# A change to a kernel

A Trainium2 kernel in raw Bass. Each change is traced through the code before it is run; then its result is given, and at the end why.

## The inputs

From the reference program:

~~~python
kernel_name = 'mk_lm_tower_d2_tok_ids512_r4_3ffe05'
~~~

The reference program's inputs, by name, type and shape:

~~~text
x: int32 [4, 1024]
itok_BS_2_50255: int32 [4, 1024]
L0_tok_weight: float32 [50257, 128]
L0_attn_A: float32 [64, 64]
L0_attn_Bm: float32 [64, 128]
L0_attn_C: float32 [128, 64]
L0_attn_gamma: float32 [128]
L0_attn_beta: float32 [128]
L0_ffn_gfc1_w: float32 [128, 128]
L0_ffn_gfc1_b: float32 [128]
L0_ffn_gfc2_w: float32 [8, 128]
L0_ffn_gfc2_b: float32 [8]
L0_ffn_W1: float32 [512, 128]
L0_ffn_b1: float32 [512]
L0_ffn_W2: float32 [128, 512]
L0_ffn_b2: float32 [128]
L0_ffn_ln_g: float32 [128]
L0_ffn_ln_b: float32 [128]
L0_ffn_tv_W1: float32 [8, 512, 128]
L0_ffn_tv_b1: float32 [8, 512]
L0_ffn_tv_W2: float32 [8, 128, 512]
L0_ffn_tv_b2: float32 [8, 128]
L0_ffn_tv_ln_g: float32 [8, 128]
L0_ffn_tv_ln_b: float32 [8, 128]
L1_attn_Wqk: float32 [128, 256]
L1_attn_bqk: float32 [256]
L1_attn_lepe_w: float32 [128, 1, 3]
L1_attn_lepe_b: float32 [128]
L1_ffn_ln1_g: float32 [128]
L1_ffn_ln1_b: float32 [128]
L1_ffn_wq: float32 [128, 128]
L1_ffn_wk: float32 [128, 128]
L1_ffn_wv: float32 [128, 128]
L1_ffn_wo: float32 [128, 128]
L1_ffn_ln2_g: float32 [128]
L1_ffn_ln2_b: float32 [128]
L1_ffn_wr: float32 [128, 64]
L1_ffn_w1: float32 [64, 128, 512]
L1_ffn_b1: float32 [64, 512]
L1_ffn_w2: float32 [64, 512, 128]
L1_ffn_b2: float32 [64, 128]
~~~

## The kernel

This version passes the check below. Parts that the changes do not touch are left out, as marked.

~~~python
from contextlib import ExitStack
import numpy as np
import concourse.bass as bass
from concourse import mybir
F32 = mybir.dt.float32
BF16 = mybir.dt.bfloat16
I32 = mybir.dt.int32
U32 = mybir.dt.uint32
ALU = mybir.AluOpType
ACT = mybir.ActivationFunctionType
AXX = mybir.AxisListType.X
P = 128
B, S, H = 4, 1024, 128
T = B * S
NT = T // P
TB = S // P
GT = 4
NG = NT // GT
GC = GT * P
EPS = 1e-5
RSQRT_MAGIC = 1597463007.0
D_STATE = 64
CHUNK = 16
NC = S // CHUNK
CLAMP = 1e6
FLT_MAX = 3.4028234e38
FFN = 512
NE0 = 8
NM = FFN // P
NH, DH = 8, 16
E1 = 64
CAP = 2 * (T * 2 // E1)
HALVES = CAP // P
ROW = H + 2
class Chain:
    def __init__(self, eng, sem):
        self.eng, self.sem, self.n = eng, sem, 0
    def step(self, ins):
        self.n += 1
        ins.then_inc(self.sem, 1)
        return ins
    def wait(self):
        self.eng.wait_ge(self.sem, self.n)
    def do(self, ins):
        self.step(ins)
        self.wait()
class Norm:
    def __init__(self, stage, tag, src, xn, banks, copy_out, ident, again=None):
# ... lines 49 to 58 left out
        self.stats_ready = stage.sem(f"{tag}_stats_ready")
        self.xn_ready = stage.sem(f"{tag}_xn_ready")
        self.turned = stage.sem(f"{tag}_turned")
        self.x_t_ready = stage.sem(f"{tag}_x_t_ready")
# ... lines 63 to 88 left out
    def rsqrt(self, dve, chain, r, var, sq):
        chain.do(dve.tensor_scalar(r.bitcast(I32), var.bitcast(I32), -0.5, RSQRT_MAGIC, ALU.mult, ALU.add))
        for _ in range(3):
            chain.do(dve.tensor_tensor(sq, r, r, ALU.mult))
            chain.do(dve.scalar_tensor_tensor(sq, sq, -0.5, var, ALU.mult, ALU.mult))
            chain.do(dve.scalar_tensor_tensor(r, sq, 1.5, r, ALU.add, ALU.mult))
    def act_apply(self, act, g):
        act.wait_ge(self.stats_ready, g + 1)
        for n in range(GT * g, GT * g + GT):
            last = act.activation(self.xn(n), self.src(n), ACT.Identity,
                                  bias=self.shift[:, n:n + 1], scale=self.rstd[:, n:n + 1])
        if self.again is not None:
            if g >= 2:
                act.wait_ge(self.turned, g - 1)
            for n in range(GT * g, GT * g + GT):
                last = act.activation(self.again(n), self.src(n), ACT.Identity,
                                      bias=self.shift2[:, n:n + 1], scale=self.rstd2[:, n:n + 1])
        last.then_inc(self.xn_ready, 1)
    def pe(self, pe, g):
        pe.wait_ge(self.xn_ready, g + 1)
        if g >= 2:
            pe.wait_ge(self.x_t_ready, g - 1)
        bank = self.banks[g % 2]
        for j in range(GT):
            last = pe.transpose(bank[:, j * P:(j + 1) * P], (self.again or self.xn)(GT * g + j), self.ident[:])
        last.then_inc(self.turned, 1)
    def act_copy(self, act, g):
        act.wait_ge(self.turned, g + 1)
        self.copy_out(act, g, self.banks[g % 2]).then_inc(self.x_t_ready, 1)
def tile_of(t):
    return lambda n: t[:, n, :]
class Stage:
    def __init__(self, nc, k, tag, recycle=False):
        self.nc, self.tag, self.ctx, self.recycle, self.sems = nc, tag, ExitStack(), recycle, []
    def __enter__(self):
        self.ctx.__enter__()
        return self
    def __exit__(self, *exc):
        if self.recycle and exc[0] is None:
            self.nc.clear_and_free_semaphores(self.sems)
            self.nc.all_engine_barrier()
        return self.ctx.__exit__(*exc)
    def sb(self, name, shape, dt):
        return self.ctx.enter_context(self.nc.sbuf_tensor(self.tag + name, shape, dt))
    def sem(self, name):
        self.sems.append(self.nc.alloc_semaphore(name=self.tag + name))
        return self.sems[-1]
def embed_and_scan(nc, d, k):
    hres = k.hres
    with Stage(nc, k, "scan_", recycle=True) as st:
        sb, sem = st.sb, st.sem
# ... lines 140 to 172 left out
        pool_chain, h1_ready = sem("pool_chain"), sem("h1_ready")
        norm = Norm(st, "n0", tile_of(hres), tile_of(e1), [k.ps[0], k.ps[1]],
                    lambda act, g, bank: act.activation(x_t[:, g * GC:(g + 1) * GC], bank[:], ACT.Copy), k.ident)
        norm2 = Norm(st, "n1", tile_of(gel), tile_of(yn), None, None, None)
        def at_pos(t, i, s):
            half = T // 2
            return t[:, s * half:(s + 1) * half].rearrange("c (m i) -> c i m", i=CHUNK)[:, i, :]
        with nc.Block() as block:
            @block.sync
            def _(sp):
                sp.dma_start(ids[:], d["ids"]).then_inc(ids_in, 16)
                for dst, src in ((k.ident[:], d["ident"]), (bm_t[:], d["bm_t"]), (c_t[:], d["c_t"]),
                                 (q_pow[:, 0, :], d["a_t"]), (p_pow[:, 0, :], d["a"]),
                                 (gamma[:], d["gamma_b"]), (beta[:], d["beta_b"])):
                    sp.dma_start(dst, src).then_inc(small_in, 16)
# ... lines 188 to 209 left out
            def _(dve):
# ... lines 211 to 226 left out
                for g in range(NG):
                    dve.wait_ge(gathered[g], 16 * 2 * GT)
                    for n in range(GT * g, GT * g + GT):
                        chain.step(dve.scalar_tensor_tensor(hres[:, n, :], e2[:, n, :], differ[:, n:n + 1],
                                                            e1[:, n, :], ALU.mult, ALU.add))
                    chain.wait()
# ... lines 233 to 256 left out
                def stats(g):
                    if g % 2 == 0:
                        dve.wait_ge(y_kept, g + 2)
                    norm2.dve(dve, chain, g)
                def scale(g):
                    dve.wait_ge(norm2.xn_ready, g + 1)
                    if g >= 2:
                        dve.wait_ge(guarded, 3 * (g - 1))
                    dve.tensor_tensor(ya[:, g % 2, :].rearrange("p (n c) -> p n c", c=H),
                                      yn[:, GT * g:GT * g + GT, :], gamma4, ALU.mult).then_inc(scaled, 1)
                def guard(g):
                    s = g % 2
                    dve.wait_ge(guarded, 3 * (g + 1))
                    chain.do(dve.tensor_tensor(known[:, s, :], yb[:, s, :], yb[:, s, :], ALU.is_equal))
                    chain.do(dve.copy_predicated(yd[:, s, :], known[:, s, :].bitcast(U32), yc[:, s, :]))
                    chain.do(dve.copy_predicated(yd[:, s, :], finite[:, s, :].bitcast(U32), yb[:, s, :]))
                    hv = hres[:, GT * g:GT * g + GT, :]
                    dve.tensor_tensor(hv, hv, yd[:, s, :].rearrange("p (n c) -> p n c", c=H), ALU.add).then_inc(h1_ready, 1)
                for g in range(NG + 2):
                    if g < NG:
# ... lines 277 to 293 left out
                def gelu(g):
                    act.wait_ge(y_done, g + 1)
                    act.activation(gel[:, GT * g:GT * g + GT, :].rearrange("p n c -> p (n c)"), k.ps[4 + g % 4][:],
                                   ACT.Gelu).then_inc(y_kept, 1)
# ... lines 298 to 353 left out
def task_ffn(nc, d, k):
    hres = k.hres
    R = P // NE0
    G1, G2 = FFN // R, H // R
    K9 = NE0 + 1
    with Stage(nc, k, "ffn_") as st:
# ... lines 360 to 399 left out
        lnb_added, h2_ready = sem("lnb_added"), sem("h2_ready")
        norm = Norm(st, "n0", tile_of(hres), tile_of(xn), [k.ps[0], k.ps[1]],
                    lambda act, g, bank: act.activation(x_t[:, g * GC:(g + 1) * GC], bank[:], ACT.Copy), k.ident)
        res = lambda n: k.ps[4 + n // GT % 4][:, n % GT * P:(n % GT + 1) * P]
# ... lines 404 to 408 left out
        with nc.Block() as block:
            @block.sync
            def _(sp):
                for dst, src in gate_loads:
                    sp.dma_start(dst, d[src]).then_inc(gate_in, 16)
                for dst, src in merge_loads:
                    sp.dma_start(dst, d[src]).then_inc(merge_in, 16)
            @block.gpsimd
            def _(pool):
                lnb4 = ln_gb[:, None, H:2 * H].to_broadcast([P, GT, H])
                pool.wait_ge(bias_kept, 2)
                for g in range(NG):
                    pool.wait_ge(norm.xn_ready, g + 1)
                    hv = hres[:, GT * g:GT * g + GT, :]
                    pool.tensor_tensor(hv, hv, lnb4, ALU.add).then_inc(lnb_added, 1)
            @block.vector
            def _(dve):
# ... lines 426 to 463 left out
                def hidden(u):
                    for m in (2, 3):
                        dve.wait_ge(hid_done, NM * u + m + 1)
                        if u >= 2:
                            dve.wait_ge(res_done, u - 1)
                        dve.tensor_scalar(hid[:, u % 2, m, :], k.ps[m][:], b1m[:, m, u // 2:u // 2 + 1], 0.0,
                                          ALU.add, ALU.max).then_inc(hid_dve, 1)
                def finish(g):
                    dve.wait_ge(norm2.xn_ready, g + 1)
                    rv = rn[:, GT * g:GT * g + GT, :]
                    hv = hres[:, GT * g:GT * g + GT, :]
                    chain.do(dve.tensor_tensor(rv, rv, lng4, ALU.mult))
                    dve.wait_ge(lnb_added, g + 1)
                    dve.tensor_tensor(hv, hv, rv, ALU.add).then_inc(h2_ready, 1)
                for u in range(NG):
                    hidden(u)
# ... lines 480 to 491 left out
                def gate(g):
                    act.wait_ge(gate_done, g + 1)
                    if g >= 2:
                        act.wait_ge(gate_summed, g - 1)
                    act.activation(gate_out[:, g % 2, :], k.ps[2 + g % 2][:], ACT.Relu, bias=gfc1_b[:, 0:1],
                                   accum_out=sums[:, g:g + 1]).then_inc(gate_summed, 1)
# ... lines 498 to 506 left out
                def hidden(u):
                    for m in (0, 1):
                        act.wait_ge(hid_done, NM * u + m + 1)
                        if u >= 2:
                            act.wait_ge(res_done, u - 1)
                        act.activation(hid[:, u % 2, m, :], k.ps[m][:], ACT.Relu,
                                       bias=b1m[:, m, u // 2:u // 2 + 1]).then_inc(hid_act, 1)
# ... lines 514 to 520 left out
            def _(pe):
                def gate(g):
                    pe.wait_ge(norm.x_t_ready, g + 1)
                    if g >= 2:
                        pe.wait_ge(gate_summed, g - 1)
                    pe.matmul(k.ps[2 + g % 2][:], gfc1_t[:], x_t[:, g * GC:(g + 1) * GC], start=True,
                              stop=True).then_inc(gate_done, 1)
# ... lines 528 to 550 left out
                pe.wait_ge(merge_kept, 2)
                for m in range(NM):
                    pe.matmul(k.ps[0][:, m * B:(m + 1) * B], tv_b1[:, m * P:(m + 1) * P], g9[:], start=True, stop=True)
                pe.matmul(k.ps[1][:, 0:2 * H], merge_w[:], tv_ln[:], start=True, stop=True).then_inc(bias_done, 1)
                pe.wait_ge(merge_kept, 8)
                pe.wait_ge(bias_kept, 2)
                def hidden(u):
                    for m in range(NM):
                        if u >= 1:
                            pe.wait_ge((hid_act, hid_dve)[m // 2], 2 * (u - 1) + m % 2 + 1)
                        pe.matmul(k.ps[m][:], w1m[:, u // 2, m * P:(m + 1) * P], x_t[:, u * GC:(u + 1) * GC],
                                  start=True, stop=True).then_inc(hid_done, 1)
                def product(u):
                    pe.wait_ge(hid_act, 2 * (u + 1))
                    pe.wait_ge(hid_dve, 2 * (u + 1))
                    if u >= 4:
                        pe.wait_ge(norm2.xn_ready, u - 3)
                    for j in range(GT):
                        n = GT * u + j
                        pe.matmul(res(n), x_t[:, n * P:(n + 1) * P], k.ident[:], start=True, stop=False)
                        pe.matmul(res(n), g9_wide[:, u // 2, :], tv_b2[:], start=False, stop=False)
                        for m in range(NM):
                            last = pe.matmul(res(n), hid[:, u % 2, m, j * P:(j + 1) * P], w2m[:, m, u // 2, :],
                                             start=False, stop=(m == NM - 1))
                    last.then_inc(res_done, 1)
                for u in range(NG + 1):
                    if u < NG:
                        hidden(u)
                    if u >= 1:
                        product(u - 1)
def linear_attention(nc, d, k):
    hres = k.hres
    BT = 2 * GC
    with Stage(nc, k, "lin_", recycle=True) as st:
        sb, sem = st.sb, st.sem
        xn = sb("xn", [P, NT, H], F32)
        x_t = sb("x_t", [P, B, S + 2], F32)
        w_qk = sb("w_qk", [P, 2 * H], F32)
        b_q = sb("b_q", [P, 1], F32)
        b_k = sb("b_k", [1, H], F32)
        ones = sb("ones", [P, P], F32)
        cos_tok, sin_tok = sb("cos_tok", [P, TB, H], F32), sb("sin_tok", [P, TB, H], F32)
        cos_feat, sin_feat = sb("cos_feat", [P, S], F32), sb("sin_feat", [P, S], F32)
        rot, rot_t = sb("rot", [P, P], F32), sb("rot_t", [P, P], F32)
        head_mask = sb("head_mask", [P, P], F32)
        head_cols = sb("head_cols", [P, NH], F32)
        lepe_w = sb("lepe_w", [P, 3], F32)
        lepe_diag = sb("lepe_diag", [P, 3, P], F32)
        lepe_b = sb("lepe_b", [P, H], F32)
        ex = sb("ex", [P, 4, GC], F32)
        rl = sb("rl", [P, 4, GC], F32)
        kk = sb("kk", [P, 2, TB, H], F32)
        k_cos, k_sin = sb("k_cos", [P, 2, TB, H], F32), sb("k_sin", [P, 2, TB, H], F32)
        qq = sb("qq", [P, 2, BT], F32)
        q_cos, q_sin = sb("q_cos", [P, 2, BT], F32), sb("q_sin", [P, 2, BT], F32)
        k_sum = sb("k_sum", [P, 2, H], F32)
        m2 = sb("m2", [P, H], F32)
        kv, kv_rot = sb("kv", [P, H], F32), sb("kv_rot", [P, H], F32)
        k_mean = sb("k_mean", [P, 1], F32)
        k_cols = sb("k_cols", [P, NH], F32)
        z = sb("z", [P, GT * NH], F32)
        mixed = sb("mixed", [P, GC], F32)
        loaded = sem("loaded")
        dve_chain, pool_chain = sem("dve_chain"), sem("pool_chain")
        pads_ready, lepe_ready, lepe_b_added = sem("pads_ready"), sem("lepe_ready"), sem("lepe_b_added")
        proj_done, elu_parts, elu_ready = sem("proj_done"), sem("elu_parts"), sem("elu_ready")
        cos_ready, sin_ready, ksum_ready = sem("cos_ready"), sem("sin_ready"), sem("ksum_ready")
        m_done, m2_kept, kv_done, kv_kept = sem("m_done"), sem("m2_kept"), sem("kv_done"), sem("kv_kept")
        kv_rot_done, kv_rot_kept = sem("kv_rot_done"), sem("kv_rot_kept")
        out_done, num_used, h3_ready = sem("out_done"), sem("num_used"), sem("h3_ready")
        def copy_out(act, g, bank):
            at = 1 + g % 2 * GC
            return act.activation(x_t[:, g // 2, at:at + GC], bank[:], ACT.Copy)
        norm = Norm(st, "n0", tile_of(hres), tile_of(xn), [k.ps[0], k.ps[1]], copy_out, k.ident)
        loads = ((w_qk[:], "w_qk"), (b_q[:], "b_q"), (b_k[:], "b_k"), (ones[:], "ones"), (cos_tok[:], "cos_tok"),
                 (sin_tok[:], "sin_tok"), (cos_feat[:], "cos_feat"), (sin_feat[:], "sin_feat"), (rot[:], "rot"),
                 (rot_t[:], "rot_t"), (head_mask[:], "head_mask"), (head_cols[:], "head_cols"),
                 (lepe_w[:], "lepe_w"), (lepe_b[:], "lepe_b"))
        UNITS = 4
        def tok(t, b, h):
            return t[:, b % 2, GT * h:GT * h + GT, :].rearrange("p n c -> p (n c)")
        with nc.Block() as block:
            @block.sync
            def _(sp):
                for dst, src in loads:
                    sp.dma_start(dst, d[src]).then_inc(loaded, 16)
                zeros_out(sp, k)
            @block.gpsimd
            def _(pool):
                pool.memset(k.xa[:], 0.0).then_inc(k.zeroed, 1)
                for b in range(B):
                    pool.memset(x_t[:, b, 0:1], 0.0).then_inc(pads_ready, 1)
                    pool.memset(x_t[:, b, S + 1:S + 2], 0.0).then_inc(pads_ready, 1)
                pool.wait_ge(loaded, 16 * len(loads))
                lepe_b4 = lepe_b[:, None, :].to_broadcast([P, GT, H])
                for g in range(NG):
                    pool.wait_ge(norm.xn_ready, g + 1)
                    hv = hres[:, GT * g:GT * g + GT, :]
                    pool.tensor_tensor(hv, hv, lepe_b4, ALU.add).then_inc(lepe_b_added, 1)
                for b in range(B):
                    for u in range(UNITS):
                        h = u % 2
                        pool.wait_ge(elu_ready, UNITS * b + u + 1)
                        if u < 2:
                            if b >= 2:
                                pool.wait_ge(m_done, b - 1)
                            pool.tensor_tensor(tok(k_sin, b, h), tok(kk, b, h),
                                               sin_tok[:, GT * h:GT * h + GT, :].rearrange("p n c -> p (n c)"),
                                               ALU.mult).then_inc(sin_ready, 1)
                        else:
                            if b >= 2:
                                pool.wait_ge(out_done, 2 * (b - 1))
                            cols = slice(h * GC, (h + 1) * GC)
                            pool.tensor_tensor(q_sin[:, b % 2, cols], qq[:, b % 2, cols], sin_feat[:, cols],
                                               ALU.mult).then_inc(sin_ready, 1)
            @block.vector
            def _(dve):
                chain = Chain(dve, dve_chain)
                norm.dve(dve, chain, 0)
                norm.dve(dve, chain, 2)
                dve.wait_ge(loaded, 16 * len(loads))
                for j in range(3):
                    dve.tensor_scalar(lepe_diag[:, j, :], k.ident[:], lepe_w[:, j:j + 1], None,
                                      ALU.mult).then_inc(lepe_ready, 1)
                def elus(b):
                    for u in range(UNITS):
                        h, n = u % 2, UNITS * b + u
                        dve.wait_ge(elu_parts, 2 * (n + 1))
                        if b >= 2:
                            dve.wait_ge(m_done if u < 2 else out_done, b - 1 if u < 2 else 2 * (b - 1))
                            dve.wait_ge(sin_ready, UNITS * (b - 2) + u + 1)
                        v = tok(kk, b, h) if u < 2 else qq[:, b % 2, h * GC:(h + 1) * GC]
                        dve.scalar_tensor_tensor(v, ex[:, n % 4, :], 1.0, rl[:, n % 4, :], ALU.min,
                                                 ALU.add).then_inc(elu_ready, 1)
                        dve.wait_ge(elu_ready, n + 1)
                        if u < 2:
                            dve.tensor_tensor(tok(k_cos, b, h), v,
                                              cos_tok[:, GT * h:GT * h + GT, :].rearrange("p n c -> p (n c)"),
                                              ALU.mult).then_inc(cos_ready, 1)
                        else:
                            cols = slice(h * GC, (h + 1) * GC)
                            dve.tensor_tensor(q_cos[:, b % 2, cols], v, cos_feat[:, cols],
                                              ALU.mult).then_inc(cos_ready, 1)
                    if b >= 2:
                        dve.wait_ge(kv_done, b - 1)
                    dve.tensor_reduce(k_sum[:, b % 2, :], kk[:, b % 2].rearrange("p n c -> p c n"), AXX,
                                      ALU.add).then_inc(ksum_ready, 1)
                def matrices(b):
                    dve.wait_ge(m_done, b + 1)
                    dve.tensor_copy(m2[:], k.ps[5][:, 0:H]).then_inc(m2_kept, 1)
                    chain.do(dve.tensor_copy(k_mean[:], k.ps[5][:, 2 * H:2 * H + 1]))
                    if b:
                        dve.wait_ge(out_done, 2 * b)
                    chain.step(dve.tensor_scalar(k_cols[:], head_cols[:], k_mean[:, 0:1], None, ALU.mult))
                    dve.wait_ge(kv_done, b + 1)
                    chain.do(dve.tensor_tensor(kv[:], k.ps[4][:, 0:H], head_mask[:], ALU.mult))
                    dve.sem_inc(kv_kept, 1)
                    dve.wait_ge(kv_rot_done, b + 1)
                    dve.tensor_copy(kv_rot[:], k.ps[5][:, H:2 * H]).then_inc(kv_rot_kept, 1)
                def outputs(g):
                    dve.wait_ge(out_done, g + 1)
                    chain.do(dve.tensor_scalar(z[:], k.ps[4][:, P:P + GT * NH], 1e-6, None, ALU.add))
                    chain.do(dve.reciprocal(z[:], z[:]))
                    chain.do(dve.tensor_tensor(mixed[:].rearrange("p (m e) -> p m e", e=DH),
                                               k.ps[6][:].rearrange("p (m e) -> p m e", e=DH),
                                               z[:, :, None].to_broadcast([P, GT * NH, DH]), ALU.mult))
                    dve.sem_inc(num_used, 1)
                    dve.wait_ge(lepe_b_added, g + 1)
                    hv = hres[:, GT * g:GT * g + GT, :].rearrange("p n c -> p (n c)")
                    chain.do(dve.tensor_tensor(hv, hv, mixed[:], ALU.add))
                    dve.tensor_tensor(hv, hv, k.ps[7][:], ALU.add).then_inc(h3_ready, 1)
                for b in range(B + 1):
                    if b + 2 < B:
                        norm.dve(dve, chain, 2 * (b + 2))
                    if b < B:
                        elus(b)
                    if b >= 1:
                        matrices(b - 1)
                        outputs(2 * b - 2)
                        outputs(2 * b - 1)
                dve.wait_ge(h3_ready, NG)
            @block.scalar
            def _(act):
                for g in (0, 1):
                    norm.act_apply(act, g)
                for g in (0, 1):
                    norm.act_copy(act, g)
                act.wait_ge(loaded, 16 * len(loads))
                for n in range(UNITS * B):
                    u = n % UNITS
                    if u == 0:
                        for g in range(n // 2 + 2, min(n // 2 + 4, NG)):
                            norm.act_apply(act, g)
                    act.wait_ge(proj_done, n + 1)
                    if n >= 4:
                        act.wait_ge(elu_ready, n - 3)
                    bias = 0.0 if u < 2 else b_q[:, 0:1]
                    act.activation(ex[:, n % 4, :], k.ps[2 + u % 2][:], ACT.Exp, bias=bias).then_inc(elu_parts, 1)
                    act.activation(rl[:, n % 4, :], k.ps[2 + u % 2][:], ACT.Relu, bias=bias).then_inc(elu_parts, 1)
                    if u == UNITS - 1:
                        for g in range(n // UNITS * 2 + 2, min(n // UNITS * 2 + 4, NG)):
                            norm.act_copy(act, g)
            @block.tensor
            def _(pe):
                for g in (0, 1):
                    norm.pe(pe, g)
                pe.wait_ge(loaded, 16 * len(loads))
                pe.wait_ge(pads_ready, 2 * B)
                pe.wait_ge(lepe_ready, 3)
                def project(b):
                    pe.wait_ge(norm.x_t_ready, 2 * b + 2)
                    for u in range(UNITS):
                        h = u % 2
                        if UNITS * b + u >= 2:
                            pe.wait_ge(elu_parts, 2 * (UNITS * b + u - 1))
                        bank = k.ps[2 + u % 2]
                        if u < 2:
                            for j in range(GT):
                                at = 1 + (GT * h + j) * P
                                out = bank[:, j * P:(j + 1) * P]
                                pe.matmul(out, ones[0:1, :], b_k[:], start=True, stop=False)
                                last = pe.matmul(out, x_t[:, b, at:at + P], w_qk[:, H:2 * H], start=False, stop=True)
                        else:
                            last = pe.matmul(bank[:], w_qk[:, 0:H], x_t[:, b, 1 + h * GC:1 + (h + 1) * GC],
                                             start=True, stop=True)
                        last.then_inc(proj_done, 1)
                def matrices(b):
                    pe.wait_ge(cos_ready, UNITS * b + 2)
                    pe.wait_ge(sin_ready, UNITS * b + 2)
                    pe.wait_ge(ksum_ready, b + 1)
                    if b:
                        pe.wait_ge(num_used, 2 * b)
                    for part, bank in ((k_cos, k.ps[4]), (k_sin, k.ps[5])):
                        for n in range(TB):
                            pe.matmul(bank[:, 0:H], part[:, b % 2, n, :], xn[:, TB * b + n, :], start=(n == 0),
                                      stop=(n == TB - 1 and part is k_sin))
                    pe.matmul(k.ps[5][:, 2 * H:2 * H + 1], k_sum[:, b % 2, :], ones[:, 0:1], start=True,
                              stop=True).then_inc(m_done, 1)
                    pe.wait_ge(m2_kept, b + 1)
                    pe.matmul(k.ps[4][:, 0:H], rot_t[:], m2[:], start=False, stop=True).then_inc(kv_done, 1)
                    pe.wait_ge(kv_kept, b + 1)
                    pe.matmul(k.ps[5][:, H:2 * H], rot[:], kv[:], start=True, stop=True).then_inc(kv_rot_done, 1)
                    pe.wait_ge(kv_rot_kept, b + 1)
                def outputs(g):
                    b, h = g // 2, g % 2
                    pe.wait_ge(cos_ready, UNITS * b + 4)
                    pe.wait_ge(sin_ready, UNITS * b + 4)
                    if g:
                        pe.wait_ge(num_used, g)
                    for j in range(GT):
                        cols = slice(h * GC + j * P, h * GC + (j + 1) * P)
                        pe.matmul(k.ps[4][:, P + j * NH:P + (j + 1) * NH], qq[:, b % 2, cols], k_cols[:], start=True, stop=True)
                        num = k.ps[6][:, j * P:(j + 1) * P]
                        pe.matmul(num, q_cos[:, b % 2, cols], kv[:], start=True, stop=False)
                        pe.matmul(num, q_sin[:, b % 2, cols], kv_rot[:], start=False, stop=True)
                    if g:
                        pe.wait_ge(h3_ready, g)
                    for j in range(GT):
                        cols = slice(h * GC + j * P, h * GC + (j + 1) * P)
                        for t in range(3):
                            last = pe.matmul(k.ps[7][:, j * P:(j + 1) * P], x_t[:, b, cols.start + t:cols.stop + t],
                                             lepe_diag[:, t, :], start=(t == 0), stop=(t == 2))
                    last.then_inc(out_done, 1)
                for b in range(B + 1):
                    if b < B:
                        project(b)
                    for g in range(2 * b + 2, min(2 * b + 4, NG)):
                        norm.pe(pe, g)
                    if b >= 1:
                        matrices(b - 1)
                        outputs(2 * b - 2)
                        outputs(2 * b - 1)
def softmax_attention(nc, d, k):
    hres = k.hres
    HG = 4
    UNITS = B * NH // HG
    STEPS = 2 * (TB // 2) * HG
    MAXES = HG * TB * 2
    AHEAD = MAXES + 12
    Q_TERMS, K_TERMS = (0, 0, 0, 1, 1, 2), (0, 1, 2, 0, 1, 0)
    ROWS = len(Q_TERMS) * DH
    SLOTS, P_SLOTS = 3, 8
    LAST = UNITS * STEPS
    GROUPS = LAST // HG
    terms_dram = nc.dram_tensor("terms_dram", (2, B, 3, H, S), BF16).ap()
    max_dram = nc.dram_tensor("max_dram", (UNITS, 3, HG, S), BF16).ap()
    with Stage(nc, k, "att_") as st:
        sb, sem = st.sb, st.sem
        xa = k.xa
        x1 = sb("x1", [P, 2, GT, H], F32)
        x_t = sb("x_t", [P, T], F32)
        att = x_t[:].rearrange("p (n c) -> p n c", c=H)
        w_q, w_k, w_v, w_o = (sb(n, [P, H], F32) for n in ("w_q", "w_k", "w_v", "w_o"))
        ln_g, ln_b = sb("ln_g", [P, 1], F32), sb("ln_b", [P, 1], F32)
        ident16 = sb("ident16", [P, P], BF16)
        vv = sb("vv", [P, NT, NH, 2 * DH], F32)
        terms = sb("terms", [P, 4, 3, GC], BF16)
        rest = sb("rest", [P, 4, GC], F32)
        q6 = sb("q6", [P, SLOTS, HG, S], BF16)
        k6 = sb("k6", [P, SLOTS, HG, S], BF16)
        probs = sb("probs", [P, P_SLOTS, 2 * GC], F32)
        maxes = sb("maxes", [P, 2, MAXES], F32)
        row_max = sb("row_max", [P, 2, MAXES // 2], F32)
        max_terms = sb("max_terms", [P, 3, MAXES // 2], BF16)
        max_rows = sb("max_rows", [3 * MAXES // 2, P], BF16)
        mixed = sb("mixed", [P, GC], F32)
        r_sum = sb("r_sum", [P, GT, HG], F32)
        att_t = sb("att_t", [P, 2, GC], F32)
        loaded, v_set, ones_set = sem("loaded"), sem("v_set"), sem("ones_set")
        dve_chain = sem("dve_chain")
        qk_done, v_done, v_kept = sem("qk_done"), sem("v_done"), sem("v_kept")
        term1, rest1, term2, term3 = sem("term1"), sem("rest1"), sem("term2"), sem("term3")
        terms_out = [sem(f"terms_out{i}") for i in range(4)]
        qk_in = [sem(f"qk_in{i}") for i in range(SLOTS)]
        max_in = [sem(f"max_in{i}") for i in range(SLOTS)]
        tile_scored, bank_freed = sem("tile_scored"), sem("bank_freed")
        max_split, max_turned, max_out = sem("max_split"), sem("max_turned"), sem("max_out")
        scored, exp_done, pv_done = sem("scored"), sem("exp_done"), sem("pv_done")
        mixed_kept, mixed_turned = sem("mixed_kept"), sem("mixed_turned")
        att_turned, att_t_ready, wo_done, h4_ready = sem("att_turned"), sem("att_t_ready"), sem("wo_done"), sem("h4_ready")
        norm = Norm(st, "n0", tile_of(hres), tile_of(xa), [k.ps[0], k.ps[1]],
                    lambda act, g, bank: act.activation(x_t[:, g * GC:(g + 1) * GC], bank[:], ACT.Identity,
                                                        bias=ln_b[:, 0:1], scale=ln_g[:, 0:1]), k.ident,
                    again=lambda n: x1[:, n // GT % 2, n % GT, :])
        loads = ((w_q[:], "w_q"), (w_k[:], "w_k"), (w_v[:], "w_v"), (w_o[:], "w_o"), (ln_g[:], "ln1_g"),
                 (ln_b[:], "ln1_b"))
        def step_of(t):
            u, s = divmod(t, STEPS)
            return u, s // (STEPS // 2), s // HG % (TB // 2), s % HG
        def max_of(i):
            u, r = divmod(i, MAXES)
            return u, r // (2 * TB), r // 2 % TB, r % 2
        def maxes_at(t):
            if t < 0:
                return range(AHEAD)
            return range(min(AHEAD + 2 * t, UNITS * MAXES), min(AHEAD + 2 * t + 2, UNITS * MAXES))
        PV_LAG, KEEP_LAG, TURN_LAG = 5, 8, 9
        def group_at(t, lag):
            n = t - lag
            return n // HG if n >= 0 and n % HG == 0 and n // HG < GROUPS else None
        def output_at(t, lag):
            g = group_at(t, lag)
            return None if g is None or g % (TB // 2) != TB // 2 - 1 else g // (TB // 2)
        SPARE = (4, 5, 7)
        stream, use_of = {}, {}
        def use(t, kind, x):
            stream[t].append((len(use_of), kind, x))
            use_of[kind, x] = len(use_of)
        for t in range(-1, LAST + TURN_LAG):
            stream[t] = []
            for i in maxes_at(t):
                use(t, "max", i)
                if i >= MAXES and i % MAXES == 3:
                    use(t, "turn_max", i // MAXES - 1)
                if i == UNITS * MAXES - 1:
                    use(t, "turn_max", UNITS - 1)
            if output_at(t, TURN_LAG) is not None:
                use(t, "turn", output_at(t, TURN_LAG))
        def spare_bank(n):
            return k.ps[SPARE[n % len(SPARE)]]
        with nc.Block() as block:
            @block.sync
            def _(sp):
                for dst, src in loads:
                    sp.dma_start(dst, d[src]).then_inc(loaded, 16)
                for n in range(2 * NG):
# ... lines 917 to 922 left out
                def load(u):
                    b, hg, slot = u // 2, u % 2, u % SLOTS
                    if u >= SLOTS:
                        sp.wait_ge(scored, STEPS * (u - SLOTS + 1))
                    for j, (dst, order) in enumerate(((q6, Q_TERMS), (k6, K_TERMS))):
                        for r, term in enumerate(order):
                            src = terms_dram[j, b, term, hg * HG * DH:(hg + 1) * HG * DH, :].rearrange(
                                "(h e) s -> e h s", e=DH)
                            sp.dma_start(dst[r * DH:(r + 1) * DH, slot], src).then_inc(qk_in[slot], 16)
                def max_rows_in(u):
                    sp.wait_ge(bank_freed, use_of["turn_max", u] + 1)
                    sp.dma_start(max_dram[u].rearrange("t h (n p) -> (t h n) p", p=P), max_rows[:]).then_inc(max_out, 16)
                    sp.wait_ge(max_out, 16 * (u + 1))
                    sp.dma_start(q6[ROWS:ROWS + 3, u % SLOTS], max_dram[u]).then_inc(max_in[u % SLOTS], 16)
# ... lines 937 to 945 left out
            def _(pool):
                pool.memset(vv[:], 0.0).then_inc(v_set, 1)
                pool.wait_ge(v_set, 1)
                pool.memset(vv[:, :, :, DH:DH + 1], 1.0).then_inc(v_set, 1)
                for n in range(2 * NG):
                    pool.wait_ge(term2, n + 1)
                    if n >= 4:
                        pool.wait_ge(terms_out[n % 4], 16 * (n // 4))
                    pool.tensor_tensor(terms[:, n % 4, 2, :], rest[:, n % 4, :], terms[:, n % 4, 1, :],
                                       ALU.subtract).then_inc(term3, 1)
            @block.vector
            def _(dve):
                chain = Chain(dve, dve_chain)
                dve.tensor_copy(ident16[:], k.ident[:]).then_inc(ones_set, 1)
                def split(g):
                    for n in (2 * g, 2 * g + 1):
                        dve.wait_ge(term1, n + 1)
                        if n >= 4:
                            dve.wait_ge(term3, n - 3)
                        dve.tensor_tensor(rest[:, n % 4, :], k.ps[2 + n % 2][:], terms[:, n % 4, 0, :],
                                          ALU.subtract).then_inc(rest1, 1)
                    dve.wait_ge(v_done, g + 1)
                    dve.wait_ge(v_set, 2)
                    dve.tensor_copy(vv[:, GT * g:GT * g + GT, :, 0:DH].rearrange("p n h e -> p (n h) e"),
                                    k.ps[4 + g % 2][:].rearrange("p (m e) -> p m e", e=DH)).then_inc(v_kept, 1)
# ... lines 971 to 978 left out
                def tile_max(n, i):
                    u, _, _, _ = max_of(i)
                    dve.wait_ge(tile_scored, i + 1)
                    dve.reduce_max(maxes[:, u % 2, i % MAXES:i % MAXES + 1], spare_bank(n)[:], AXX).then_inc(bank_freed, 1)
                def split_max(u):
                    dve.wait_ge(bank_freed, use_of["max", MAXES * (u + 1) - 1] + 1)
                    pair = maxes[:, u % 2, :].rearrange("p (m t) -> p m t", t=2)
                    m, r = row_max[:, 0, :], row_max[:, 1, :]
                    chain.do(dve.tensor_tensor(m, pair[:, :, 0], pair[:, :, 1], ALU.max))
                    if u:
                        dve.wait_ge(max_turned, u)
                    chain.do(dve.tensor_scalar(max_terms[:, 0, :], m, -1.0, None, ALU.mult))
                    chain.do(dve.scalar_tensor_tensor(r, m, -1.0, max_terms[:, 0, :], ALU.mult, ALU.subtract))
                    chain.do(dve.tensor_copy(max_terms[:, 1, :], r))
                    dve.tensor_tensor(max_terms[:, 2, :], r, max_terms[:, 1, :], ALU.subtract).then_inc(max_split, 1)
                def keep_max(n, u):
                    dve.wait_ge(max_turned, u + 1)
                    if u:
                        dve.wait_ge(max_out, 16 * u)
                    dve.tensor_copy(max_rows[:], spare_bank(n)[0:3 * MAXES // 2, 0:P // 2].bitcast(BF16)).then_inc(bank_freed, 1)
# ... lines 999 to 1018 left out
                for g in range(NG):
                    dve.wait_ge(wo_done, g + 1)
                    hv = xa[:, GT * g:GT * g + GT, :].rearrange("p n c -> p (n c)")
                    dve.tensor_tensor(hv, hv, k.ps[2 + g % 2][:], ALU.add).then_inc(h4_ready, 1)
                dve.wait_ge(h4_ready, NG)
            @block.scalar
# ... lines 1025 to 1027 left out
                def split(g):
                    for n in (2 * g, 2 * g + 1):
                        act.wait_ge(qk_done, n + 1)
                        if n >= 4:
                            act.wait_ge(terms_out[n % 4], 16 * (n // 4))
                        act.activation(terms[:, n % 4, 0, :], k.ps[2 + n % 2][:], ACT.Copy).then_inc(term1, 1)
                    for n in (2 * g, 2 * g + 1):
                        act.wait_ge(rest1, n + 1)
                        act.activation(terms[:, n % 4, 1, :], rest[:, n % 4, :], ACT.Copy).then_inc(term2, 1)
# ... lines 1037 to 1064 left out
                def project(g):
                    pe.wait_ge(norm.x_t_ready, g + 1)
                    for j, w in enumerate((w_q, w_k)):
                        if g:
                            pe.wait_ge(rest1, 2 * g - 1 + j)
                        pe.matmul(k.ps[2 + j][:], w[:], x_t[:, g * GC:(g + 1) * GC], start=True,
                                  stop=True).then_inc(qk_done, 1)
                    if g >= 2:
                        pe.wait_ge(v_kept, g - 1)
                    for j in range(GT):
                        n = GT * g + j
                        last = pe.matmul(k.ps[4 + g % 2][:, j * P:(j + 1) * P], x_t[:, n * P:(n + 1) * P], w_v[:],
                                         start=True, stop=True)
                    last.then_inc(v_done, 1)
# ... lines 1079 to 1085 left out
                def take_bank(n):
                    if n >= len(SPARE):
                        pe.wait_ge(bank_freed, n - len(SPARE) + 1)
                    return spare_bank(n)
                def first_pass(n, i):
                    u, h, qt, half = max_of(i)
                    slot = u % SLOTS
                    if i % MAXES == 0:
                        pe.wait_ge(qk_in[slot], 16 * 12 * (u // SLOTS + 1))
                    pe.matmul(take_bank(n)[:], q6[0:ROWS, slot, h, qt * P:(qt + 1) * P],
                              k6[0:ROWS, slot, h, half * GC:(half + 1) * GC], start=True,
                              stop=True).then_inc(tile_scored, 1)
                def turn_max(n, u):
                    pe.wait_ge(max_split, u + 1)
                    pe.wait_ge(ones_set, 1)
                    pe.transpose(take_bank(n)[0:3 * MAXES // 2, 0:P // 2].bitcast(BF16),
                                 max_terms[:].rearrange("p t m -> p (t m)"), ident16[:]).then_inc(max_turned, 1)
# ... lines 1103 to 1128 left out
                def turn(n, o):
                    pe.wait_ge(mixed_kept, o + 1)
                    bank = take_bank(n)
                    for j in range(GT):
                        last = pe.transpose(bank[:, j * P:(j + 1) * P], mixed[:, j * P:(j + 1) * P], k.ident[:])
                    last.then_inc(mixed_turned, 1)
# ... lines 1135 to 1149 left out
                def out_proj(g):
                    pe.wait_ge(att_t_ready, g + 1)
                    if g >= 2:
                        pe.wait_ge(h4_ready, g - 1)
                    for j in range(GT):
                        last = pe.matmul(k.ps[2 + g % 2][:, j * P:(j + 1) * P], att_t[:, g % 2, j * P:(j + 1) * P],
                                         w_o[:], start=True, stop=True)
                    last.then_inc(wo_done, 1)
# ... lines 1158 to 1166 left out
def experts(nc, d, k, out):
    hres, xa = k.hres, k.xa
    A = 2 * NT
    SLOT_ROWS = E1 * CAP
    FAR = float(SLOT_ROWS)
    buf, y_dram = k.buf, k.y_dram
    RT = 512 // E1
    W_SLOTS, X_SLOTS = 16, 8
    W_LAG = 6
    BITS = 16
    WORDS = E1 // BITS
    with Stage(nc, k, "rt_") as st:
# ... lines 1179 to 1185 left out
        def load_weights(sp, e):
            s = e % W_SLOTS
            sp.dma_start(w1[:, s], d["moe_w1"][e]).then_inc(w_in[s], 16)
            sp.dma_start(w2[:, s].rearrange("p m c -> p (m c)"), d["moe_w2"][e]).then_inc(w_in[s], 16)
            sp.dma_start(b2[:, s], d["moe_b2"][e:e + 1, :].to_broadcast([P, H])).then_inc(w_in[s], 16)
# ... lines 1191 to 1203 left out
            before = sb("before", [P, P], BF16)
# ... lines 1205 to 1236 left out
                def _(sp):
                    for dst, src in loads:
                        sp.dma_start(dst, d[src]).then_inc(loaded, 16)
                    for e in range(W_SLOTS):
                        load_weights(sp, e)
# ... lines 1242 to 1268 left out
                    def scale(g):
                        dve.wait_ge(norm.turned, g + 1)
                        v = x2[:, GT * g:GT * g + GT, :]
                        dve.tensor_tensor(v, v, g4, ALU.mult).then_inc(scaled, 1)
                    def choose(j):
                        dve.wait_ge(logit_kept, j + 1)
                        for n in range(RT * j, RT * j + RT):
                            chain.step(dve.max(top[:, n, :], logit[:, n, :]))
                        chain.wait()
                        for n in range(RT * j, RT * j + RT):
                            chain.step(dve.max_index(top_at[:, n, :], top[:, n, :], logit[:, n, :]))
# ... lines 1280 to 1349 left out
                    def logits(act, j):
                        act.wait_ge(logit_done, j + 1)
                        act.activation(logit[:, RT * j:RT * j + RT, :].rearrange("p n e -> p (n e)"), k.ps[2 + j][:],
                                       ACT.Copy).then_inc(logit_kept, 1)
# ... lines 1354 to 1367 left out
                    def places(j):
                        pe.wait_ge(logit_kept, j + 1)
                        pe.wait_ge(hot_ready, j + 1)
                        tiles = slice(RT * j, RT * j + RT)
                        pe.matmul(k.ps[2 + j][:], before[:], both[:, 0, tiles, :].rearrange("p n e -> p (n e)"),
                                  start=True, stop=False)
                        pe.matmul(k.ps[2 + j][:], ones16[:], both[:, 1, tiles, :].rearrange("p n e -> p (n e)"),
                                  start=False, stop=True).then_inc(prefix_done, 1)
# ... lines 1376 to 1389 left out
        with Stage(nc, k, "moe_") as st3:
# ... lines 1391 to 1409 left out
            def load_masks(eng):
                return [eng.value_load(mask[0:1, i:i + 1], min_val=0, max_val=2 ** BITS - 1) for i in range(WORDS)]
            def has_second(masks, e):
                return (masks[e // BITS] & (1 << e % BITS)) > 0
            def load_results(eng, g):
                for i in range(X_SLOTS):
                    eng.wait_ge(y_out[i], 16 * E1 // X_SLOTS)
                eng.wait_ge(second_out, E1)
                src = y_dram[2 * GC * g:2 * GC * (g + 1), :].rearrange("(n p c) h -> p n (c h)", p=P, c=2)
                eng.dma_start(y_got[:, GT * g:GT * g + GT].rearrange("p n c h -> p n (c h)"), src).then_inc(got[g], 16)
            with nc.Block() as block:
                @block.sync
                def _(sp):
# ... lines 1423 to 1440 left out
                    for g in range(NG):
                        sp.wait_ge(summed, g + 1)
                        sp.dma_start(out[g * GC:(g + 1) * GC, :].rearrange("(n p) c -> p n c", p=P),
                                     hres[:, GT * g:GT * g + GT, :]).then_inc(stored, 16)
                    sp.wait_ge(stored, 16 * NG)
                @block.gpsimd
# ... lines 1447 to 1454 left out
                        def write(t, done):
                            at = dest[:, e % (2 * X_SLOTS), t:t + 1]
                            pool.indirect_dma_start(y_dram, bass.IndirectOffsetOnAxis(ap=at, axis=0), ye[:, s, t, :],
                                                    None, bounds_check=2 * T - 1,
                                                    oob_is_err=False).then_inc(done, 16)
# ... lines 1460 to 1466 left out
                def _(dve):
                    dve.memset(xe[:], 0.0).then_inc(xe_set, 1)
                    chain = Chain(dve, dve_chain)
                    for e in range(E1 + 2):
# ... lines 1471 to 1481 left out
                        if e >= 2:
# ... lines 1483 to 1487 left out
                            dve.tensor_tensor(ye[:, f % X_SLOTS], k.ps[6 + f % 2][:, 0:CAP].rearrange("p (t c) -> p t c", c=H),
                                              b2[:, f % W_SLOTS, None, :].to_broadcast([P, HALVES, H]),
                                              ALU.add).then_inc(y_kept, 1)
                    chain.do(dve.tensor_tensor(hres[:], hres[:], xa[:], ALU.add))
                    for g in range(NG):
                        dve.wait_ge(got[g], 16)
                        for c in range(2):
                            for n in range(GT * g, GT * g + GT):
                                chain.step(dve.scalar_tensor_tensor(hres[:, n, :], y_got[:, n, c, :], gate[:, n, c:c + 1],
                                                                    hres[:, n, :], ALU.mult, ALU.add))
                            chain.wait()
                        dve.sem_inc(summed, 1)
                @block.scalar
                def _(act):
                    act.wait_ge(b1_in, 16)
                    for e in range(E1):
                        for m in range(NM):
                            act.wait_ge(hid_done, NM * e + m // 2 * 2 + 2)
                            if e >= 2:
                                act.wait_ge(y_done, e - 1)
                            bank = k.ps[2 + 2 * (e % 2) + m // 2]
                            act.activation(he[:, e % 2, m, :], bank[:, m % 2 * CAP:(m % 2 + 1) * CAP],
                                           ACT.Gelu_apprx_tanh, bias=b1[:, e, m:m + 1]).then_inc(hid_kept, 1)
                    for g in range(1, NG, 2):
                        load_results(act, g)
# ... lines 1513 to 1515 left out
                    def turn(e):
                        pe.wait_ge(x_in[e % X_SLOTS], 16 * (e // X_SLOTS + 1))
                        if e >= 2:
                            pe.wait_ge(x_kept, e - 1)
                        for t in range(HALVES):
                            last = pe.transpose(k.ps[e % 2][:, t * P:(t + 1) * P], xe[:, e % X_SLOTS, t, 0:H], k.ident[:])
                        last.then_inc(turned, 1)
                    def up(e, halves):
                        for m in range(NM):
                            if e >= 2:
                                pe.wait_ge(hid_kept, NM * (e - 2) + m // 2 * 2 + 2)
                            bank = k.ps[2 + 2 * (e % 2) + m // 2]
                            pe.matmul(bank[:, m % 2 * CAP:m % 2 * CAP + halves * P], w1[:, e % W_SLOTS, m * P:(m + 1) * P],
                                      xe_t[:, e % 2, 0:halves * P], start=True, stop=True).then_inc(hid_done, 1)
                    def down(e, halves):
                        for t in range(halves):
                            for m in range(NM):
                                last = pe.matmul(k.ps[6 + e % 2][:, t * P:(t + 1) * P], he[:, e % 2, m, t * P:(t + 1) * P],
                                                 w2[:, e % W_SLOTS, m, :], start=(m == 0), stop=(m == NM - 1))
                        last.then_inc(y_done, 1)
# ... lines 1536 to 1553 left out
def zeros_out(sp, k):
    zeros = k.xa[:].rearrange("p n c -> p (n c)")
    sp.wait_ge(k.zeroed, 1)
    for dram, cols in ((k.buf, E1 * CAP * ROW // P), (k.y_dram, 2 * T * H // P)):
        flat = dram.rearrange("(p r) c -> p (r c)", p=P)
        for c0 in range(0, cols, NT * H):
            width = min(NT * H, cols - c0)
            sp.dma_start(flat[:, c0:c0 + width], zeros[:, 0:width]).then_inc(k.buf_cleared, 16)
class Keep:
    CLEARS = -(-E1 * CAP * ROW // (T * H)) + 2 * T * H // (T * H)
STAGES = [embed_and_scan, task_ffn, linear_attention, softmax_attention]
def build(nc, d, out, stages=None, last=True):
    with ExitStack() as ctx:
        k = Keep()
        k.ctx = ctx
        k.hres = ctx.enter_context(nc.sbuf_tensor("hres", [P, NT, H], F32))
        k.ident = ctx.enter_context(nc.sbuf_tensor("ident", [P, P], F32))
        k.xa = ctx.enter_context(nc.sbuf_tensor("xa", [P, NT, H], F32))
        k.psum = ctx.enter_context(nc.psum_tensor("psum", [P, 8 * 512], F32))
        k.ps = [k.psum[:, 512 * i:512 * i + 512] for i in range(8)]
        k.stored = ctx.enter_context(nc.semaphore("stored"))
        k.zeroed = ctx.enter_context(nc.semaphore("zeroed"))
        k.buf_cleared = ctx.enter_context(nc.semaphore("buf_cleared"))
        k.buf = nc.dram_tensor("buf_dram", (E1 * CAP, ROW), F32).ap()
        k.y_dram = nc.dram_tensor("y_dram", (2 * T, H), F32).ap()
# ... lines 1579 to 1584 left out
        with nc.Block() as block:
            @block.sync
            def _(sp):
                sp.dma_start(out.rearrange("(n p) c -> p n c", p=P), k.hres[:]).then_inc(stored, 16)
                sp.wait_ge(stored, 16)
def layout(inp):
# ... lines 1591 to 1607 left out
    a.update({
# ... lines 1609 to 1612 left out
        "delta": c(np.tile(np.eye(R, dtype=np.float32), (NE0, 1))),
# ... lines 1614 to 1621 left out
    angle = np.tile(np.concatenate([freqs, freqs], -1), (1, NH))
# ... lines 1623 to 1653 left out
def kernel(**inputs):
    import concourse.bacc as _bacc
    from concourse.bass_utils import run_bass_kernel_spmd as _run
    nc = _bacc.Bacc("TRN2", target_bir_lowering=False, num_devices=1)
    arrays = layout(inputs)
    d = {n: nc.dram_tensor("in_" + n, a.shape, mybir.dt.from_np(a.dtype), kind="ExternalInput").ap() for n, a in arrays.items()}
    out = nc.dram_tensor("out", (T, H), F32, kind="ExternalOutput").ap()
    build(nc, d, out)
    r = _run(nc, [{"in_" + n: a for n, a in arrays.items()}], core_ids=[0])
    return r.results[0]["out"].reshape(B, S, H)
~~~

## The check

Each version is built for the chip and then run in the instruction-level simulator with its race detector on. The run must end, and the outputs must be finite and agree with the reference within bounds. A version can fail by a data race, a semaphore race, a deadlock, NaN or inf, wrong values, a read of memory that it has not written, or a refusal by the build. The simulator fills memory that was never written with NaN and refuses most reads of bytes that still belong to an earlier tile.

## Change 1, to the kernel above

~~~diff
--- before.py
+++ after.py
@@ -814,11 +814,12 @@
                 for b in range(B + 1):
                     if b < B:
                         project(b)
+                    if b >= 1:
+                        matrices(b - 1)
+                        outputs(2 * b - 2)
                     for g in range(2 * b + 2, min(2 * b + 4, NG)):
                         norm.pe(pe, g)
                     if b >= 1:
-                        matrices(b - 1)
-                        outputs(2 * b - 2)
                         outputs(2 * b - 1)
 def softmax_attention(nc, d, k):
     hres = k.hres
~~~

### Trace

1. The diff has one hunk, in the tensor queue of `linear_attention`. For b >= 1, `matrices(b - 1)` and `outputs(2 * b - 2)` move ahead of the `norm.pe` loop, and `outputs(2 * b - 1)` stays after it. Touched: banks 4 to 7 (matrices, outputs), banks 0 and 1 (`norm.pe`), `turned`, `m_done`, `kv_done`, `kv_rot_done`, `out_done`. No shape or index changes.

2. Sizes: T = 4096, NT = 32, GT = 4, so NG = 8; B = 4, UNITS = 4. The new PE order is:
   - before the loop: `norm.pe` 0, 1
   - b=0: project(0), norm.pe 2, 3
   - b=1: project(1), matrices(0), outputs(0), norm.pe 4, 5, outputs(1)
   - b=2: project(2), matrices(1), outputs(2), norm.pe 6, 7, outputs(3)
   - b=3 and b=4: the norm range is empty, so the order is as before.

3. Are the operands of the moved reads still covered? `matrices(b)` reads `xn` of groups 2b and 2b+1. For matrices(0) the `xn_ready` waits of norm.pe 0 and 1 precede it; for matrices(1), those of 2 and 3 at b=0; for matrices(2), those of 4 and 5 at b=1. `outputs(g)` reads `x_t[:, b]`, covered by `pe.wait_ge(norm.x_t_ready, 2 * b + 2)` in `project(b)`. Covered in every trip.

4. Do the banks clash? norm.pe(4) writes bank 0 after `x_t_ready` >= 3, meaning copy 2 has read it; norm.pe(5) writes bank 1 after 4. The moved matmuls use banks 4 to 7 with their own waits, and no accumulation group spans the swap. There is no clash.

5. Who waits for the delayed transposes? `act_copy` has `act.wait_ge(self.turned, g + 1)`. ACT order: apply 0, 1; copy 0, 1; at n=0 apply 2, 3; after n=3 copy 2, 3; at n=4 apply 4, 5; after n=7 copy 4, 5; at n=8 apply 6, 7. So ACT reaches apply(6) only after copy(4) sees `turned` >= 5 and copy(5) sees 6. Those increments come from norm.pe 4 and 5.

6. Can PE reach norm.pe(4)? It must first pass matrices(0), which begins with `pe.wait_ge(cos_ready, 2)`, `pe.wait_ge(sin_ready, 2)` and `pe.wait_ge(ksum_ready, 1)` with b = 0 filled in. `cos_ready` and `ksum_ready` come from DVE `elus(0)`, which waits on `elu_parts` up to 8 (ACT n=0..3, fed by project(0)). For b < 2 elus waits on neither `sin_ready` nor `m_done`. These two are met.

7. `sin_ready` comes only from the gpsimd queue. Its program first runs `for g in range(NG): pool.wait_ge(norm.xn_ready, g + 1)`, adding `lepe_b4` for each of eight groups, and only then enters the `for b in range(B)` loop with `.then_inc(sin_ready, 1)`. So even the first `sin_ready` increment needs `xn_ready` >= 8.

8. `xn_ready` rises once per `act_apply` (`last.then_inc(self.xn_ready, 1)`). Before copy(4), ACT has applied groups 0 to 5, so `xn_ready` = 6. Pool passes g = 0..5 and stops at g = 6, wanting 7.

9. Closing the chain: PE at matrices(0) has `sin_ready` = 0 and wants 2. Pool wants `xn_ready` 7 and has 6. ACT gets through n = 4..7 (project(1) is issued before matrices(0); `elu_ready` n-3 is at most 4, given by elus(0)), then stops at copy(4), wanting `turned` 5 with 4 present. `turned` 5 comes from norm.pe(4), behind matrices(0) on PE. That is a cycle PE -> Pool -> ACT -> PE.

10. Does the old order escape it? There norm.pe 4 and 5 preceded matrices(0). They need `xn_ready` 5 and 6 (apply 4, 5 at n=4) and `x_t_ready` 3 and 4 (copies after n=3). `turned` then reaches 6, ACT reaches n=8 and applies 6 and 7, Pool sees 8, and `sin_ready` rises. The old order was what broke the cycle.

11. Could another line raise these counts? `Norm.__init__` and `Norm.dve` are partly left out. The ACT and gpsimd blocks of this stage are fully printed, and the printed increments of `turned` and `xn_ready` are one per group. DVE cannot help: elus(1) finishes and DVE then blocks in matrices(0) on `m_done` 1.

12. Weighing: no data hazard was found, but the three-way wait holds on every schedule, since each engine's waits run in program order. The run is expected to stop in `linear_attention` at b=1, with PE, Pool, ACT and DVE all blocked. The forecast is a deadlock.

Verdict before the run: it deadlocks (chance of passing: 2 in 100).

### Result

The version deadlocked.

~~~text
DeadlockException: Deadlock detected!
simulate(): machine quiescent with 29 timeline(s) still parked — deadlock:
  core 0 I-2538: parked on SemWait { wait: SyncWait { sync_type: semaphore, id: 151, ant_name: Some("lin_n0_xn_ready"), wait_mode: sem_ge_imm, wait_value: Some(7), wait_reg: None }, receive_overhead_ns: 35 }
  core 0 I-2786: parked on SemWait { wait: SyncWait { sync_type: semaphore, id: 141, ant_name: Some("lin_m_done"), wait_mode: sem_ge_imm, wait_value: Some(1), wait_reg: None }, receive_overhead_ns: 7 }
[cut]
~~~

## Trying a fix

Steps 7 to 9 found this cycle: the message's `lin_n0_xn_ready` wait for 7 is Pool's bias add of group 6, and its `lin_m_done` wait for 1 is DVE's `matrices(0)`. Pool must give the early `sin_ready` increments before it asks for groups 6 and 7.

~~~diff
--- before.py
+++ after.py
@@ -644,9 +644,9 @@
                 pool.wait_ge(loaded, 16 * len(loads))
                 lepe_b4 = lepe_b[:, None, :].to_broadcast([P, GT, H])
-                for g in range(NG):
-                    pool.wait_ge(norm.xn_ready, g + 1)
-                    hv = hres[:, GT * g:GT * g + GT, :]
-                    pool.tensor_tensor(hv, hv, lepe_b4, ALU.add).then_inc(lepe_b_added, 1)
                 for b in range(B):
+                    for g in range(2 * b + 2 if b else 0, min(2 * b + 4, NG)):
+                        pool.wait_ge(norm.xn_ready, g + 1)
+                        hv = hres[:, GT * g:GT * g + GT, :]
+                        pool.tensor_tensor(hv, hv, lepe_b4, ALU.add).then_inc(lepe_b_added, 1)
                     for u in range(UNITS):
                         h = u % 2
~~~

Pool now adds groups 0 to 3, then 4 and 5, then 6 and 7, before b = 0, 1 and 2. `matrices(0)` needs only `xn_ready` 4 through Pool; `matrices(1)` needs 6, given at ACT n = 4. Each group is added once, in order, so the `lepe_b_added` counts hold and come before the DVE waits that need them. The remaining risk is a wait in the left-out part of `Norm.dve`, which is unlikely to close a new cycle. Chance of passing: 93 in 100.

The patched version passed the check.

The run confirms that the Pool order ends the deadlock and shows no second fault that the check can find; the patched version was not run on a chip. The patch cures the cycle and keeps every line of the change. It gives up Pool's freedom to add groups 4 to 7 before the first products. The forecast's remark on `Norm.dve` rested on left-out lines, and no such wait closed a cycle.

## Why change 1 failed

A queue runs its waits in program order, so an increment late in a queue depends on every wait in front of it. Here Pool's loop over all eight groups stood ahead of its first `.then_inc(sin_ready, 1)`. The same loop stands in the first passing kernel, where `norm.pe` 4 and 5 preceded `matrices(0)`, so that ACT could reach groups 6 and 7. A chip would hang too: the code's waits can never be met, and the Trainium skill's page on debugging hangs lists unsatisfiable semaphore waits as a cause.

The trace in hindsight. The trace's forecast of a deadlock was right. Step 7 decided it, by noticing that the first `sin_ready` increment sits behind eight `xn_ready` waits; steps 8 and 9 closed the cycle. The PE and ACT values, `sin_ready` 2 and `turned` 5, follow from the code, not from the printed part of the message. Step 11 called `Norm.__init__` and `Norm.dve` partly left out, but of `Norm.dve` no line is printed; Pool's parked wait settles that nothing there raised `xn_ready` further.

To carry over. When work is moved earlier on one engine's queue past the step that feeds another engine, follow each wait of the moved work through the full program order of the queue that signals it. A loop over all groups ahead of the first increment can need the very step that was delayed.
